# Building the Toeplitz operand on chip: dividing the row shifts among Pool, ScalarE and VectorE, and ordering the Pool instructions

A Trainium2 kernel in raw Bass, reviewed for correctness before it was run.

## The reference

~~~python
import numpy as np
import jax
import jax.numpy as jnp
def _softmax(x, axis=-1):
    return jax.nn.softmax(x, axis=axis)
def _gelu(x):
    return jax.nn.gelu(x, approximate=True)
def _silu(x):
    return jax.nn.silu(x)
def _sigmoid(x):
    return jax.nn.sigmoid(x)
def _layernorm(x, axis=-1, eps=1e-05):
    m = jnp.mean(x, axis=axis, keepdims=True)
    v = jnp.var(x, axis=axis, keepdims=True)
    return (x - m) / jnp.sqrt(v + eps)
def _scatter_add(tgt, idx, src, axis=0):
    return tgt.at[idx].add(src)
def _segment_sum(src, seg, n):
    return jax.ops.segment_sum(src, seg, n)
kernel_name = 'mk_cond_resid_d2_seqx_r2_b08f0a'
def setup_inputs(seed: int=0):
    np.random.seed(seed)
    _w = jnp.asarray
    def _rec_inputs():
        import jax
        import jax.numpy as jnp
        _rk = jax.random.key(seed)
        x = -0.0003929 + 0.9999 * jax.random.normal(jax.random.fold_in(_rk, 1), (128, 128, 512), jnp.float32)
        _lenS = 128 - jax.random.randint(jax.random.fold_in(_rk, 7), (128,), 0, max(1, 128 // 4) + 1, jnp.int32)
        _lenS2 = 128 - jax.random.randint(jax.random.fold_in(_rk, 8), (128,), 0, max(1, 128 // 4) + 1, jnp.int32)
        cond_1024 = 0.00061147 + 0.102565 * jax.random.normal(jax.random.fold_in(_rk, 11), (128, 512), jnp.float32)
        return (x, cond_1024)
    x, cond_1024 = _rec_inputs()
    def _L0_cond_setup():
        import jax, jax.numpy as jnp
        import numpy as np
        key = jax.random.key(seed)
        ks = jax.random.split(key, 8)
        B, L, D, N, K = (4, 2048, 512, 64, 4)
        return {'x': jax.random.normal(ks[0], (B, L, D), dtype=jnp.float32), 'conv_w': jax.random.normal(ks[1], (K, 1, D), dtype=jnp.float32) * 0.1, 'conv_b': jnp.zeros((D,), dtype=jnp.float32), 'Wp': jax.random.normal(ks[2], (D, 2 * N), dtype=jnp.float32) * (1.0 / np.sqrt(D)), 'bp': jnp.zeros((2 * N,), dtype=jnp.float32), 'Ws': jax.random.normal(ks[3], (D, N), dtype=jnp.float32) * (1.0 / np.sqrt(D)), 'bs': jnp.zeros((N,), dtype=jnp.float32), 'A_log': jax.random.normal(ks[4], (N,), dtype=jnp.float32) * 0.02, 'dt_log': jax.random.normal(ks[5], (N,), dtype=jnp.float32) * 0.02, 'Wo': jax.random.normal(ks[6], (N, D), dtype=jnp.float32) * (1.0 / np.sqrt(N)), 'bo': jnp.zeros((D,), dtype=jnp.float32)}
    _L0_cond_all = _L0_cond_setup()
    _L0_cond_in = {k: v for k, v in _L0_cond_all.items() if k in ('conv_b', 'Wp', 'bp', 'Ws', 'bs', 'A_log', 'dt_log', 'Wo', 'bo')}
    del _L0_cond_all
    def _L1_cond_setup():
        import jax, jax.numpy as jnp
        import numpy as np
        N, T, D, H = (128, 256, 512, 512)
        key = jax.random.key(seed)
        k1, k2, k3, k4 = jax.random.split(key, 4)
        x = jax.random.normal(k1, (N, T, D), dtype=jnp.float32)
        h0 = jax.random.normal(k2, (N, H), dtype=jnp.float32)
        Wx = jax.random.normal(k3, (D, H), dtype=jnp.float32) / np.sqrt(D)
        Wh = jax.random.normal(k4, (H, H), dtype=jnp.float32) / np.sqrt(H)
        b = jnp.zeros((H,), dtype=jnp.float32)
        return {'x': x, 'h0': h0, 'Wx': Wx, 'Wh': Wh, 'b': b}
    _L1_cond_all = _L1_cond_setup()
    _L1_cond_in = {k: v for k, v in _L1_cond_all.items() if k in ('Wx', 'Wh', 'b')}
    del _L1_cond_all
    return {'x': x, 'cond_1024': cond_1024, 'L0_cond_conv_b': _L0_cond_in['conv_b'], 'L0_cond_Wp': _L0_cond_in['Wp'], 'L0_cond_bp': _L0_cond_in['bp'], 'L0_cond_Ws': _L0_cond_in['Ws'], 'L0_cond_bs': _L0_cond_in['bs'], 'L0_cond_A_log': _L0_cond_in['A_log'], 'L0_cond_dt_log': _L0_cond_in['dt_log'], 'L0_cond_Wo': _L0_cond_in['Wo'], 'L0_cond_bo': _L0_cond_in['bo'], 'L1_cond_Wx': _L1_cond_in['Wx'], 'L1_cond_Wh': _L1_cond_in['Wh'], 'L1_cond_b': _L1_cond_in['b']}
def reference(x, cond_1024, L0_cond_conv_b, L0_cond_Wp, L0_cond_bp, L0_cond_Ws, L0_cond_bs, L0_cond_A_log, L0_cond_dt_log, L0_cond_Wo, L0_cond_bo, L1_cond_Wx, L1_cond_Wh, L1_cond_b):
    import jax
    import jax.numpy as jnp
    def _L0_cond_ref(x, conv_w, conv_b, Wp, bp, Ws, bs, A_log, dt_log, Wo, bo):
        import jax, jax.numpy as jnp
        import numpy as np
        B, L, D = x.shape
        K = conv_w.shape[0]
        N = Ws.shape[1]
        x_pad = jnp.pad(x, ((0, 0), (K - 1, 0), (0, 0)))
        conv = conv_b + sum((x_pad[:, k:k + L, :] * conv_w[k, 0] for k in range(K)))
        proj = conv @ Wp + bp
        B_t = jax.nn.softplus(proj[..., :N])
        C_t = jnp.tanh(proj[..., N:])
        u = x @ Ws + bs
        A = -jax.nn.softplus(A_log)
        dt = jax.nn.softplus(dt_log)
        decay = 1.0 + dt * A
        def step(state, inputs):
            u_t, b_t, c_t = inputs
            state = decay * state + dt * b_t * u_t
            return (state, c_t * state)
        init = jnp.zeros((B, N), dtype=x.dtype)
        xs = tuple((jnp.swapaxes(a, 0, 1) for a in (u, B_t, C_t)))
        _, ys = jax.lax.scan(step, init, xs, unroll=4)
        y = jnp.swapaxes(ys, 0, 1)
        return y @ Wo + bo
    def _L1_cond_ref(x, h0, Wx, Wh, b):
        import jax, jax.numpy as jnp
        import numpy as np
        N, T, D, H = (128, 256, 512, 512)
        xW = jnp.einsum('ntd,dh->tnh', x, Wx) + b
        def step(h, xw_t):
            h_next = jnp.tanh(h @ Wh + xw_t)
            return (h_next, h_next)
        _, hs = jax.lax.scan(step, h0, xW)
        return jnp.swapaxes(hs, 0, 1)
    x = x + _L0_cond_ref(x, cond_1024[:, None, :], L0_cond_conv_b, L0_cond_Wp, L0_cond_bp, L0_cond_Ws, L0_cond_bs, L0_cond_A_log, L0_cond_dt_log, L0_cond_Wo, L0_cond_bo)
    x = x + _L1_cond_ref(x, cond_1024, L1_cond_Wx, L1_cond_Wh, L1_cond_b)
    return x
_drawn_inputs = setup_inputs
def setup_inputs(seed=0):
    import zlib
    import numpy as np
    out = dict(_drawn_inputs(seed))
    spreads = {'L0_cond_conv_b': (0.0, 0.1),
     'L0_cond_bp': (0.0, 0.1),
     'L0_cond_bs': (0.0, 0.1),
     'L0_cond_bo': (0.0, 0.1),
     'L1_cond_b': (0.0, 0.1)}
    factors = {'L0_cond_A_log': 8.0, 'L0_cond_dt_log': 8.0}
    for name, (base, spread) in spreads.items():
        noise = np.random.default_rng([zlib.crc32(name.encode()), seed]).standard_normal(out[name].shape)
        drawn = base * np.exp(spread * noise) if base else spread * noise
        out[name] = jnp.asarray(drawn.astype(out[name].dtype))
    for name, factor in factors.items():
        out[name] = (out[name] * factor).astype(out[name].dtype)
    return out
~~~

## The kernel before

This version failed with a data race:

~~~text
RaceCondition: Serialization hazard (Pool instruction with Q7 core 6 reading SBUF partitions 96-111 then Pool instruction with Q7 core 0 reading SBUF partitions 96-111): the earlier instruction is Pool instruction #7 and engine Pool is only synchronized with Pool instructions through #5 when the current instruction issues; two Q7 cores both reading, or both writing, the same 16 SBUF partitions at the same time can corrupt data and hang the Pool engine (seen on trn2 hardware). Make the Pool engine wait for the earlier instruction's completion before it issues the current one.
Earlier instruction:
I-335 :  PL TensorScalarAffineSelect out=[dt.float32@ident_set:[[128, 128], [1, 128]]] in=[R[Pool_val_1065353216_336], dt.float32@ident_set:[[128, 128], [1, 128]]] base=0 pattern=[[-1, 128]] channel_multiplier=1 compare_op=AluOpType.not_equal fill_value=nan  update:S[ident_ready]++1
Current instruction:
I-340 :  PL TensorCopy wait:S[t_loaded0]>=16 out=[dt.float32@ring_set+524352:[[8192, 32], [256, 4], [1, 192]]] in=[dt.float32@ring_set+786432:[[8192, 32], [256, 4], [1, 192]]]  update:S[shifted_pool]++1
~~~

~~~python
from contextlib import ExitStack
import concourse.bass as bass
from concourse import mybir
F32 = mybir.dt.float32
F32R = mybir.dt.float32r
U32 = mybir.dt.uint32
ALU = mybir.AluOpType
ACT = mybir.ActivationFunctionType
BATCH = 128
TIME = 128
D = 512
N = 64
P = 128
KC = D // P
RING = 4
SHIFTED = 20
Q = P // 4
CH = 8
PER_BANK = 4
BANKS = P // PER_BANK
G = 4
GROUPS = TIME // G
SOFT_SLOTS = 2
EARLY = 2
LAST = KC - 1
VECTORS = 2 * KC + 5
WP = 3 * N
SLOTS = 4
PAIRS = BANKS // 2
LAG = 2
DMA = 16
def wait(engine, sem, value):
    if not isinstance(value, int) or value > 0:
        engine.wait_ge(sem, value)
def build(nc, x_rev, x_dtb, hankel, h0_t, vectors, Wp, Ws, Wo, Wx, Wh, b, out):
    ctx = ExitStack()
    with ctx:
        def sb(stack, name, shape, dt=F32):
            return stack.enter_context(nc.sbuf_tensor(name, shape, dt))
        def sem(name):
            return ctx.enter_context(nc.semaphore(name))
        bank = [ctx.enter_context(nc.psum_tensor(f"bank{i}", [P, 512], F32)) for i in range(8)]
        CONV = bank[0:4]
        TURN, PROJ = bank[4:6], bank[6:8]
        LAST_TURN, LAST_PROJ = bank[0:2] + bank[7:8], bank[2:5]
        ZB, HB, XB, UB = bank[0:2], bank[2:4], bank[6:8] + bank[4:6], bank[5]
        FIRST_XB = (bank[6], bank[5], bank[6], bank[5])
        bc = sb(ctx, "bc", [P, TIME * BATCH])
        ident = sb(ctx, "ident", [P, P])
        wp_hi = sb(ctx, "wp_hi", [P, LAST, WP], F32R)
        with ExitStack() as unsplit_wp:
            wp_f = sb(unsplit_wp, "wp_f", [P, KC, WP])
        wp_lo = sb(ctx, "wp_lo", [P, LAST, WP], F32R)
        wp_last = sb(ctx, "wp_last", [P, WP])
        with ExitStack() as split:
            turned_hl = sb(split, "turned_hl", [P, 2, 2, 512], F32R)
        turned = sb(ctx, "turned", [P, SLOTS, 512])
        vec = sb(ctx, "vec", [P, VECTORS])
        bo_c, bp_c, bs_c, logs = vec[:, 0:KC], vec[:, KC:KC + 2], vec[0:N, KC + 2:KC + 3], vec[:, KC + 3:KC + 5]
        conv_b = vec[:, KC + 5:]
        rates = sb(ctx, "rates", [P, 4])
        rates_e = sb(ctx, "rates_e", [P, 2])
        ws_hl = sb(ctx, "ws_hl", [P, KC, 2 * N], F32R)
        wx_hi = sb(ctx, "wx_hi", [P, KC, D], F32R)
        wh_hi = sb(ctx, "wh_hi", [P, KC, D], F32R)
        hT_hi = sb(ctx, "hT_hi", [P, KC, BATCH], F32R)
        with ExitStack() as unsplit:
            wx_f = sb(unsplit, "wx_f", [P, KC, D])
            wh_f = sb(unsplit, "wh_f", [P, KC, D])
            h0_f = sb(unsplit, "h0_f", [P, KC, BATCH])
            wo_f = sb(unsplit, "wo_f", [P, D])
            ws_f = sb(unsplit, "ws_f", [P, KC, N])
        wx_lo = sb(ctx, "wx_lo", [P, KC, D], F32R)
        wh_lo = sb(ctx, "wh_lo", [P, KC, D], F32R)
        hT_lo = sb(ctx, "hT_lo", [P, KC, BATCH], F32R)
        wo_lo = sb(ctx, "wo_lo", [P, D], F32R)
        wo_hi = sb(ctx, "wo_hi", [P, D], F32R)
        soft_slots = sb(ctx, "soft_slots", [P, SOFT_SLOTS, 512])
        with ExitStack() as first:
            conv = sb(first, "conv", [P, P, P])
            ring = sb(first, "ring", [P, RING, 2, CH * P])
        x1_f1 = sb(ctx, "x1_f1", [P, KC, G, BATCH])
        u_lo = sb(ctx, "u_lo", [N, G * BATCH])
        u_sum = sb(ctx, "u_sum", [P, G * BATCH])
        v_f = sb(ctx, "v_f", [P, G, BATCH])
        s_f = sb(ctx, "s_f", [P, G, BATCH])
        y_f = sb(ctx, "y_f", [P, G * BATCH])
        y_hl = sb(ctx, "y_hl", [P, G * BATCH], F32R)
        x1_f0 = sb(ctx, "x1_f0", [P, KC, G, BATCH])
        x1_hi = sb(ctx, "x1_hi", [P, KC, G, BATCH], F32R)
        x_f1 = sb(ctx, "x_f1", [P, KC, G, BATCH])
        b_rows = sb(ctx, "b_rows", [P, D])
        z_f = sb(ctx, "z_f", [P, D])
        h_f = sb(ctx, "h_f", [P, D])
        c_f = sb(ctx, "c_f", [P, G * BATCH])
        with ExitStack() as gap:
            sb(gap, "gap", [P, 6, 512])
            x1_lo = sb(gap, "x1_lo", [P, KC, G, BATCH], F32R)
            x_f0 = sb(gap, "x_f0", [P, KC, G, BATCH])
            x_hi = sb(gap, "x_hi", [P, KC, G, BATCH], F32R)
            x_lo = sb(gap, "x_lo", [P, KC, G, BATCH], F32R)
        x_f, x1_f = (x_f0, x_f1), (x1_f0, x1_f1)
        def soft(q):
            return soft_slots[:, q if isinstance(q, int) and q < EARLY else 0]
        def rows_of_b(par):
            return slice(N, P) if par else slice(0, N)
        def rows_of_c(par):
            return rows_of_b(1 - par)
        def f(ap):
            return ap.bitcast(F32)
        def t_part(slot):
            return ring[:, slot, 0].rearrange("p (j l i) -> p j l i", j=CH // 2, i=2)
        def x_part(slot):
            return ring[:, slot, 1].rearrange("p (d b) -> p d b", d=CH)
        def conv_room(c, m):
            if c % 2 == 0:
                return conv[:, bass.ts(m, PER_BANK)]
            return conv[:, :, bass.ts(m, PER_BANK)]
        def conv_out(c, m):
            if c % 2 == 0:
                return CONV[m % 4][:].rearrange("p (d l) -> p d l", d=PER_BANK)
            return CONV[m % 4][:].rearrange("p (d l) -> p l d", d=PER_BANK)
        def conv_at(c, t):
            return conv[:, :, t] if c % 2 == 0 else conv[:, t]
        def turn_bank(c, m):
            return LAST_TURN[m % 3] if c == LAST else TURN[m % 2]
        def proj_bank(c, m):
            return LAST_PROJ[m % 3] if c == LAST else PROJ[m % 2]
        def turned_slot(c, m):
            return turned[:, (BANKS * c + m) % SLOTS]
        t_loaded = [sem(f"t_loaded{i}") for i in range(RING)]
        x_part_loaded = [sem(f"x_part_loaded{i}") for i in range(RING)]
        t_zeroed = sem("t_zeroed")
        shifted_pool = sem("shifted_pool")
        shifted_dve = sem("shifted_dve")
        conv_done = sem("conv_done")
        conv_copied_act = sem("conv_copied_act")
        conv_copied_dve = sem("conv_copied_dve")
        turn_done = sem("turn_done")
        turn_copied = sem("turn_copied")
        turn_rest = sem("turn_rest")
        wp_ready = sem("wp_ready")
        wp_loaded = sem("wp_loaded")
        proj_done = sem("proj_done")
        proj_added = sem("proj_added")
        ident_zero = sem("ident_zero")
        ident_ready = sem("ident_ready")
        vec_loaded = sem("vec_loaded")
        ws_wo_loaded = sem("ws_wo_loaded")
        rate_step = sem("rate_step")
        rate_act = sem("rate_act")
        wo_scaled = sem("wo_scaled")
        wx_loaded = sem("wx_loaded")
        wh_loaded = sem("wh_loaded")
        h0_loaded = sem("h0_loaded")
        b_loaded = sem("b_loaded")
        pool_step = sem("pool_step")
        weights_ready = sem("weights_ready")
        abs_ready = sem("abs_ready")
        exp_ready = sem("exp_ready")
        ln_ready = sem("ln_ready")
        b_ready = sem("b_ready")
        x_loaded = [sem(f"x_loaded{i}") for i in range(2)]
        xhi_ready = sem("xhi_ready")
        xlo_ready = sem("xlo_ready")
        u_done = sem("u_done")
        ulo_ready = sem("ulo_ready")
        usum_ready = sem("usum_ready")
        c_ready = sem("c_ready")
        v_ready = sem("v_ready")
        s_ready = sem("s_ready")
        y_ready = sem("y_ready")
        yhi_ready = sem("yhi_ready")
        ylo_ready = sem("ylo_ready")
        wo_done = sem("wo_done")
        x1_ready = sem("x1_ready")
        x1hi_ready = sem("x1hi_ready")
        x1lo_ready = sem("x1lo_ready")
        z_done = sem("z_done")
        zsum_ready = sem("zsum_ready")
        h_ready = sem("h_ready")
        ht_done = sem("ht_done")
        hthi_ready = sem("hthi_ready")
        htlo_ready = sem("htlo_ready")
        out_ready = sem("out_ready")
        stored = [sem(f"stored{i}") for i in range(2)]
        def groups(engine, body):
            body(0, 0, True, False, EARLY)
            body(1, 1, True, False, EARLY)
            with engine.Fori(1, PAIRS - EARLY) as pair:
                body(2 * pair, 0, False, False, pair + EARLY)
                body(2 * pair + 1, 1, False, False, pair + EARLY)
            for g in range(GROUPS - 2 * EARLY, GROUPS):
                body(g, g % 2, False, g == GROUPS - 1, None)
        def toeplitz(n):
            return bass.AP(hankel.tensor, n * (CH // 2 * 4 * P), [[2, P], [4 * P, CH // 2], [1, 2 * TIME]])
        def toeplitz_low(n):
            return bass.AP(hankel.tensor, n * (CH // 2 * 4 * P) + 2 * (P - Q), [[2, Q], [4 * P, CH // 2], [1, 2 * TIME]])
        def shift_to(slot, q):
            return t_part(slot)[Q * q:Q * (q + 1), :, (3 - q) * Q:P]
        def shift_from(slot, q):
            return t_part(slot)[3 * Q:P, :, 0:(q + 1) * Q]
        block = ctx.enter_context(nc.Block())
        @block.sync
        def _(sp):
            def load_ring(n, slot):
                t_rows = ring[:, slot, 0].rearrange("p (j k) -> p j k", j=CH // 2)
                if n < SHIFTED:
                    sp.dma_start(t_rows[P - Q:P], toeplitz_low(n)).then_inc(t_loaded[slot], DMA)
                else:
                    sp.dma_start(t_rows, toeplitz(n)).then_inc(t_loaded[slot], DMA)
                sp.dma_start(x_part(slot), x_rev[:, bass.ds(n * CH, CH), :]).then_inc(x_part_loaded[slot], DMA)
            for n in range(RING):
                load_ring(n, n)
                if n == 1:
                    sp.dma_start(vec[:], vectors).then_inc(vec_loaded, DMA)
            sp.dma_start(wp_f[:], Wp.rearrange("(c p) n -> p c n", p=P)).then_inc(wp_loaded, DMA)
            for n in range(RING, D // CH):
                sp.wait_ge(conv_done, CH // PER_BANK * (n - RING + 1))
                load_ring(n, n % RING)
                if n == 20:
                    sp.dma_start(wo_f[0:N, :], Wo).then_inc(ws_wo_loaded, DMA)
                    sp.dma_start(ws_f[:], Ws.rearrange("(c p) n -> p c n", p=P)).then_inc(ws_wo_loaded, DMA)
                if n == 24:
                    sp.dma_start(wx_f[:], Wx.rearrange("(c p) n -> p c n", p=P)).then_inc(wx_loaded, DMA)
                if n == 28:
                    sp.dma_start(wh_f[:], Wh.rearrange("(c p) n -> p c n", p=P)).then_inc(wh_loaded, DMA)
                    sp.dma_start(h0_f[:], h0_t.rearrange("(c p) b -> p c b", p=P)).then_inc(h0_loaded, DMA)
            def load_x(g, slot):
                sp.dma_start(x_f[slot][:], x_dtb[:, bass.ds(g * G, G), :].rearrange("(c p) t b -> p c t b", p=P))\
                  .then_inc(x_loaded[slot], DMA)
            sp.wait_ge(conv_done, BANKS * KC - 4)
            load_x(0, 0)
            sp.wait_ge(turn_done, BANKS * LAST + 24)
            load_x(1, 1)
            sp.dma_start(b_rows[:], b.partition_broadcast(P)).then_inc(b_loaded, DMA)
            def stores_and_loads(g, par, first, last, q):
                if not (last or (isinstance(g, int) and g == GROUPS - 2)):
                    sp.wait_ge(x1_ready, KC * (g + 1))
                    load_x(g + 2, par)
                for s in range(0, G, 1 if last else G):
                    n = 1 if last else G
                    sp.wait_ge(out_ready, G * g + s + n)
                    sp.dma_start(out[:, bass.ds(g * G + s, n), :].rearrange("(c p) t b -> p c t b", p=P),
                                 x1_f[par][:, :, s:s + n]).then_inc(stored[par], DMA)
            groups(sp, stores_and_loads)
            sp.wait_ge(stored[0], DMA * (GROUPS // 2))
            sp.wait_ge(stored[1], DMA * (GROUPS // 2 - 1 + G))
        @block.gpsimd
        def _(pool):
            nc.gpsimd.memset(ident[:], 0.0).then_inc(ident_zero, 1)
            pool.wait_ge(ident_zero, 1)
            nc.gpsimd.affine_select(out=ident[:], in_=ident[:], compare_op=ALU.not_equal, fill=1.0, base=0,
                                    pattern=[[-1, P]], channel_multiplier=1).then_inc(ident_ready, 1)
            def shift(n):
                slot = n % RING
                if n < RING:
                    pool.wait_ge(t_zeroed, n + 1)
                pool.wait_ge(t_loaded[slot], DMA * (n // RING + 1))
                for q in (2, 0):
                    nc.gpsimd.tensor_copy(shift_to(slot, q), shift_from(slot, q)).then_inc(shifted_pool, 1)
            for n in range(SHIFTED):
                shift(n)
                if n == 10:
                    pool.wait_ge(wp_loaded, DMA)
                    nc.gpsimd.tensor_copy(wp_hi[:], wp_f[:, 0:LAST]).then_inc(wp_ready, 1)
                if n == 13:
                    pool.wait_ge(wp_ready, 1)
                    nc.gpsimd.tensor_tensor(wp_lo[:], wp_f[:, 0:LAST], f(wp_hi[:]), ALU.subtract).then_inc(wp_ready, 1)
            pool.wait_ge(ws_wo_loaded, 2 * DMA)
            nc.gpsimd.tensor_copy(ws_hl[:, :, 0:N], ws_f[:]).then_inc(pool_step, 1)
            pool.wait_ge(pool_step, 1)
            nc.gpsimd.tensor_tensor(ws_hl[:, :, N:2 * N], ws_f[:], f(ws_hl[:, :, 0:N]), ALU.subtract)\
              .then_inc(weights_ready, 1)
            pool.wait_ge(wo_scaled, 2)
            pool.wait_ge(weights_ready, 1)
            nc.gpsimd.tensor_copy(wo_hi[:], wo_f[:]).then_inc(pool_step, 1)
            pool.wait_ge(pool_step, 2)
            nc.gpsimd.tensor_tensor(wo_lo[:], wo_f[:], f(wo_hi[:]), ALU.subtract).then_inc(weights_ready, 1)
            pool.wait_ge(wx_loaded, DMA)
            nc.gpsimd.tensor_copy(wx_hi[:], wx_f[:]).then_inc(pool_step, 1)
            pool.wait_ge(pool_step, 3)
            nc.gpsimd.tensor_tensor(wx_lo[:], wx_f[:], f(wx_hi[:]), ALU.subtract).then_inc(weights_ready, 1)
            pool.wait_ge(wh_loaded, DMA)
            nc.gpsimd.tensor_copy(wh_hi[:], wh_f[:]).then_inc(pool_step, 1)
            pool.wait_ge(pool_step, 4)
            nc.gpsimd.tensor_tensor(wh_lo[:], wh_f[:], f(wh_hi[:]), ALU.subtract).then_inc(weights_ready, 1)
            pool.wait_ge(h0_loaded, DMA)
            nc.gpsimd.tensor_copy(hT_hi[:], h0_f[:]).then_inc(hthi_ready, 1)
            pool.wait_ge(hthi_ready, 1)
            nc.gpsimd.tensor_tensor(hT_lo[:], h0_f[:], f(hT_hi[:]), ALU.subtract).then_inc(htlo_ready, 1)
            def split_x(g, par):
                pool.wait_ge(x_loaded[par], DMA)
                wait(pool, u_done, g)
                nc.gpsimd.tensor_copy(x_hi[:], x_f[par][:]).then_inc(xhi_ready, 1)
            def x_rest(g, par):
                pool.wait_ge(xhi_ready, g + 1)
                nc.gpsimd.tensor_tensor(x_lo[:], x_f[par][:], f(x_hi[:]), ALU.subtract).then_inc(xlo_ready, 1)
            def x1_rest(g, par, chunks=range(KC)):
                for c in chunks:
                    pool.wait_ge(x1hi_ready, KC * g + c + 1)
                    nc.gpsimd.tensor_tensor(x1_lo[:, c], x1_f[par][:, c], f(x1_hi[:, c]), ALU.subtract)\
                      .then_inc(x1lo_ready, 1)
            pool.wait_ge(conv_done, BANKS * KC - 2)
            split_x(0, 0)
            pool.wait_ge(conv_done, BANKS * KC)
            x_rest(0, 0)
            x1_rest(0, 0)
            split_x(1, 1)
            x_rest(1, 1)
            with pool.Fori(0, GROUPS // 2 - 1) as pair:
                for g, par in ((2 * pair + 1, 1), (2 * pair + 2, 0)):
                    x1_rest(g, par)
                    x_rest(g + 1, 1 - par)
            x1_rest(GROUPS - 1, 1)
        @block.scalar
        def _(act):
            nc.scalar.preload_act_table_set("natural_log_exp_and_others")
            act.wait_ge(rate_step, 1)
            nc.scalar.activation(rates_e[:], rates[:, 0:2], ACT.Exp).then_inc(rate_act, 1)
            act.wait_ge(rate_act, 1)
            nc.scalar.activation(rates[:, 2:4], rates_e[:], ACT.Ln, bias=1.0).then_inc(rate_act, 1)
            def copy_conv(c, m):
                act.wait_ge(conv_done, BANKS * c + m + 1)
                nc.scalar.copy(conv_room(c, m), conv_out(c, m))\
                  .then_inc(conv_copied_act, 1)
            def copy_turned(c, m):
                act.wait_ge(turn_done, BANKS * c + m + 1)
                out = turned_slot(c, m) if c == LAST else turned_hl[:, 0, m % 2]
                nc.scalar.activation(out, turn_bank(c, m)[:], ACT.Identity, bias=conv_b[:, c:c + 1])\
                  .then_inc(turn_copied, 1)
            act.wait_ge(vec_loaded, DMA)
            for m in range(0, BANKS, 2):
                copy_conv(0, m)
            for c in range(KC - 1):
                for m in range(BANKS):
                    copy_turned(c, m)
                    copy_conv(c + 1, m)
            nc.scalar.preload_act_table_set("exp_and_others")
            def u_copy(g):
                act.wait_ge(u_done, g + 1)
                nc.scalar.copy(u_lo[:], UB[N:P, :]).then_inc(ulo_ready, 1)
            def tanh_c(g, par):
                wait(act, y_ready, g)
                cols = bass.ds(g * (G * BATCH), G * BATCH)
                nc.scalar.activation(c_f[N:P, :], bc[rows_of_c(par), cols], ACT.Tanh).then_inc(c_ready, 1)
            def soft_exp(q):
                act.wait_ge(abs_ready, 2 * q + 2)
                nc.scalar.activation(soft(q), soft(q), ACT.Exp, scale=-1.0).then_inc(exp_ready, 1)
            def soft_ln(q):
                act.wait_ge(exp_ready, q + 1)
                nc.scalar.activation(soft(q), soft(q), ACT.Ln, bias=1.0).then_inc(ln_ready, 1)
            def split_x(g, par):
                act.wait_ge(x_loaded[par], DMA * ((g - par) // 2 + 1) if isinstance(g, int) else (g - par) * (DMA // 2) + DMA)
                wait(act, u_done, g)
                nc.scalar.copy(x_hi[:], x_f[par][:]).then_inc(xhi_ready, 1)
            def y_copy(g):
                act.wait_ge(y_ready, g + 1)
                wait(act, wo_done, KC * g)
                nc.scalar.copy(y_hl[N:P, :], y_f[N:P, :]).then_inc(yhi_ready, 1)
            def x1_copy(g, par, chunks=range(KC)):
                for c in chunks:
                    act.wait_ge(x1_ready, KC * g + c + 1)
                    nc.scalar.copy(x1_hi[:, c], x1_f[par][:, c]).then_inc(x1hi_ready, 1)
            for m in range(BANKS):
                copy_turned(LAST, m)
                if m == 3:
                    act.wait_ge(proj_added, BANKS * LAST + 1)
                    c_0 = bc[rows_of_c(0), 0:G * BATCH]
                    nc.scalar.activation(c_0, c_0, ACT.Tanh).then_inc(c_ready, 1)
                    nc.scalar.preload_act_table_set("natural_log_exp_and_others")
                if m in (5, 7):
                    soft_exp((m - 5) // 2)
                if m in (6, 8):
                    soft_ln((m - 6) // 2)
                if m == 8:
                    nc.scalar.preload_act_table_set("exp_and_others")
                if m == 9:
                    u_copy(0)
                if m == 15:
                    y_copy(0)
                if m in (20, 21, 24, 25):
                    x1_copy(0, 0, ((20, 21, 24, 25).index(m),))
            def steps(g, par, first, last, q):
                for s in range(G):
                    t = g * G + s
                    act.wait_ge(zsum_ready, t + 1)
                    nc.scalar.activation(h_f[:], z_f[:], ACT.Tanh).then_inc(h_ready, 1)
                    if s == 2 and not last:
                        y_copy(g + 1)
                    act.wait_ge(ht_done, t + 1)
                    nc.scalar.copy(hT_hi[:], HB[s % 2][:].rearrange("p (c b) -> p c b", c=KC)).then_inc(hthi_ready, 1)
                    if last:
                        continue
                    if q is not None and par == 0 and s == 3:
                        nc.scalar.preload_act_table_set("natural_log_exp_and_others")
                        soft_ln(q)
                        nc.scalar.preload_act_table_set("exp_and_others")
                    if s == 0:
                        u_copy(g + 1)
                        tanh_c(g + 1, 1 - par)
                        if q is not None and par == 0:
                            soft_exp(q)
                    if s == 2:
                        x1_copy(g + 1, 1 - par)
                    if s == 1 and not (isinstance(g, int) and g == GROUPS - 2):
                        split_x(g + 2, par)
            groups(act, steps)
        @block.vector
        def _(dve):
            for slot in range(RING):
                nc.vector.memset(t_part(slot)[0:3 * Q, :, 0:3 * Q], 0.0).then_inc(t_zeroed, 1)
            def shift(n):
                slot = n % RING
                if n < RING:
                    dve.wait_ge(t_zeroed, n + 1)
                dve.wait_ge(t_loaded[slot], DMA * (n // RING + 1))
                nc.vector.tensor_copy(shift_to(slot, 1), shift_from(slot, 1)).then_inc(shifted_dve, 1)
            shift(0)
            shift(1)
            dve.wait_ge(vec_loaded, DMA)
            nc.vector.scalar_tensor_tensor(out=rates[:, 0:2], in0=logs, scalar=-1.0, in1=logs, op0=ALU.mult, op1=ALU.min)\
              .then_inc(rate_step, 1)
            dve.wait_ge(rate_act, 2)
            nc.vector.scalar_tensor_tensor(out=rates_e[:], in0=logs, scalar=0.0, in1=rates[:, 2:4], op0=ALU.max, op1=ALU.add)\
              .then_inc(rate_step, 1)
            dve.wait_ge(rate_step, 2)
            nc.vector.tensor_tensor(rates[:, 0:1], rates_e[:, 0:1], rates_e[:, 1:2], ALU.mult).then_inc(rate_step, 1)
            dve.wait_ge(rate_step, 3)
            nc.vector.tensor_scalar(rates[:, 1:2], rates[:, 0:1], -1.0, 1.0, ALU.mult, ALU.add).then_inc(rate_step, 1)
            decay = rates[N:P, 1:2]
            def copy_conv(c, m):
                dve.wait_ge(conv_done, BANKS * c + m + 1)
                nc.vector.tensor_copy(conv_room(c, m), conv_out(c, m))\
                  .then_inc(conv_copied_dve, 1)
            def add_proj(c, m):
                dve.wait_ge(proj_done, BANKS * c + m + 1)
                cols = bass.ts(m, 512)
                if c == 0:
                    nc.vector.tensor_scalar(bc[:, cols], proj_bank(c, m)[:], bp_c[:, m % 2:m % 2 + 1], None, ALU.add)\
                      .then_inc(proj_added, 1)
                else:
                    nc.vector.tensor_tensor(bc[:, cols], proj_bank(c, m)[:], bc[:, cols], ALU.add).then_inc(proj_added, 1)
            def turn_rest_of(c, m):
                dve.wait_ge(turn_copied, BANKS * c + m + 1)
                nc.vector.scalar_tensor_tensor(out=turned_hl[:, 1, m % 2], in0=turn_bank(c, m)[:], scalar=conv_b[:, c:c + 1],
                                               in1=f(turned_hl[:, 0, m % 2]), op0=ALU.add, op1=ALU.subtract)\
                  .then_inc(turn_rest, 1)
            for m in range(1, BANKS, 2):
                shift(m // 2 + 2)
                copy_conv(0, m)
            for n in range(BANKS // 2 + 2, SHIFTED):
                shift(n)
            for c in range(KC - 1):
                for m in range(BANKS):
                    turn_rest_of(c, m)
                    if m > 0:
                        add_proj(c, m - 1)
                add_proj(c, BANKS - 1)
                if c == 1:
                    dve.wait_ge(ws_wo_loaded, 2 * DMA)
                    nc.vector.tensor_scalar(wo_f[N:P, :], wo_f[0:N, :], rates_e[0:N, 1:2], None, ALU.mult)\
                      .then_inc(wo_scaled, 1)
                    dve.wait_ge(wo_scaled, 1)
                    nc.vector.tensor_scalar(wo_f[0:N, :], wo_f[0:N, :], rates_e[0:N, 1:2], None, ALU.mult)\
                      .then_inc(wo_scaled, 1)
            def soft_abs(q, par):
                rows = rows_of_b(par)
                nc.vector.tensor_scalar(soft(q)[rows, :].bitcast(U32), bc[rows, bass.ds((2 * q + par) * 512, 512)].bitcast(U32),
                                        0x7fffffff, None, ALU.bitwise_and).then_inc(abs_ready, 1)
            def soft_sum(q, par):
                dve.wait_ge(ln_ready, q + 1)
                rows = rows_of_b(par)
                v = bc[rows, bass.ds((2 * q + par) * 512, 512)]
                nc.vector.scalar_tensor_tensor(out=v, in0=v, scalar=0.0, in1=soft(q)[rows, :], op0=ALU.max, op1=ALU.add)\
                  .then_inc(b_ready, 1)
            def u_to_v(g, par):
                dve.wait_ge(ulo_ready, g + 1)
                rows = rows_of_b(par)
                nc.vector.scalar_tensor_tensor(out=u_sum[rows, :], in0=UB[0:N, :], scalar=bs_c, in1=u_lo[:],
                                               op0=ALU.add, op1=ALU.add).then_inc(usum_ready, 1)
                dve.wait_ge(usum_ready, g + 1)
                cols = bass.ds(g * (G * BATCH), G * BATCH)
                nc.vector.tensor_tensor(v_f[N:P].rearrange("p t b -> p (t b)"), u_sum[rows, :], bc[rows, cols], ALU.mult)\
                  .then_inc(v_ready, 1)
                dve.wait_ge(v_ready, g + 1)
            def state(g, s):
                if isinstance(g, int) and g == 0 and s == 0:
                    nc.vector.tensor_copy(s_f[N:P, 0], v_f[N:P, 0]).then_inc(s_ready, 1)
                else:
                    dve.wait_ge(s_ready, G * g + s)
                    nc.vector.scalar_tensor_tensor(out=s_f[N:P, s], in0=s_f[N:P, (s - 1) % G], scalar=decay,
                                                   in1=v_f[N:P, s], op0=ALU.mult, op1=ALU.add).then_inc(s_ready, 1)
            def state_to_y(g):
                dve.wait_ge(s_ready, G * (g + 1))
                dve.wait_ge(c_ready, g + 1)
                c = bc[rows_of_c(0), 0:G * BATCH] if isinstance(g, int) and g == 0 else c_f[N:P, :]
                nc.vector.tensor_tensor(y_f[N:P, :], s_f[N:P].rearrange("p t b -> p (t b)"), c, ALU.mult)\
                  .then_inc(y_ready, 1)
            def y_rest(g):
                dve.wait_ge(yhi_ready, g + 1)
                nc.vector.tensor_tensor(y_hl[0:N, :], y_f[N:P, :], f(y_hl[N:P, :]), ALU.subtract).then_inc(ylo_ready, 1)
            def x1_sum(g, par, chunks):
                if 0 in chunks:
                    if isinstance(g, int):
                        wait(dve, stored[par], DMA * ((g - par) // 2))
                    else:
                        dve.wait_ge(stored[par], (g - par) * (DMA // 2))
                banks = FIRST_XB if isinstance(g, int) and g == 0 else XB
                for c in chunks:
                    dve.wait_ge(wo_done, KC * g + c + 1)
                    nc.vector.scalar_tensor_tensor(out=x1_f[par][:, c].rearrange("p t b -> p (t b)"), in0=banks[c][:],
                                                   scalar=bo_c[:, c:c + 1],
                                                   in1=x_f[par][:, c].rearrange("p t b -> p (t b)"),
                                                   op0=ALU.add, op1=ALU.add).then_inc(x1_ready, 1)
            summed = {6: (0, 0), 7: (0, 1), 8: (1, 0), 10: (1, 1)}
            for m in range(BANKS):
                add_proj(LAST, m)
                if m < 2 * EARLY:
                    dve.wait_ge(proj_added, BANKS * LAST + m + 1)
                    soft_abs(m // 2, m % 2)
                if m in summed:
                    soft_sum(*summed[m])
                if m == 9:
                    dve.wait_ge(b_ready, 1)
                    u_to_v(0, 0)
                if m in (10, 11):
                    state(0, 2 * (m - 10))
                    state(0, 2 * (m - 10) + 1)
                if m == 12:
                    state_to_y(0)
                if m == 14:
                    y_rest(0)
                if m in (17, 18, 21, 22):
                    x1_sum(0, 0, ((17, 18, 21, 22).index(m),))
            dve.wait_ge(b_loaded, DMA)
            def steps(g, par, first, last, q):
                for s in range(G):
                    t = g * G + s
                    turned_h = HB[s % 2][:].rearrange("p (c b) -> p c b", c=KC)
                    dve.wait_ge(z_done, t + 1)
                    nc.vector.tensor_tensor(z_f[:], ZB[s % 2][:], b_rows[:], ALU.add).then_inc(zsum_ready, 1)
                    if s == 2 and not last:
                        y_rest(g + 1)
                    if q is not None and s == 0 and par == 0:
                        soft_abs(q, 0)
                        soft_abs(q, 1)
                    if q is not None and s < 2 and par == 1:
                        soft_sum(q, s)
                    dve.wait_ge(hthi_ready, t + 2)
                    nc.vector.tensor_tensor(hT_lo[:], turned_h, f(hT_hi[:]), ALU.subtract).then_inc(htlo_ready, 1)
                    if s == 2 and not last:
                        x1_sum(g + 1, 1 - par, range(0, 2))
                    nc.vector.tensor_tensor(x1_f[par][:, :, s, :], turned_h, x1_f[par][:, :, s, :], ALU.add)\
                      .then_inc(out_ready, 1)
                    if last:
                        continue
                    if s == 0:
                        u_to_v(g + 1, 1 - par)
                        state(g + 1, 0)
                        state(g + 1, 1)
                    if s == 1:
                        state(g + 1, 2)
                        state(g + 1, 3)
                        state_to_y(g + 1)
                    if s == 2:
                        x1_sum(g + 1, 1 - par, range(2, KC))
            groups(dve, steps)
        @block.tensor
        def _(pe):
            pe.wait_ge(ident_ready, 1)
            def convolution(c, m):
                for d in range(PER_BANK * m, PER_BANK * (m + 1)):
                    n = P // CH * c + d // CH
                    slot = n % RING
                    if d % CH == 0:
                        pe.wait_ge(t_loaded[slot], DMA * (n // RING + 1))
                        if n < SHIFTED:
                            pe.wait_ge(shifted_pool, 2 * (n + 1))
                            pe.wait_ge(shifted_dve, n + 1)
                        pe.wait_ge(x_part_loaded[slot], DMA * (n // RING + 1))
                    if d % PER_BANK == 0 and m >= 4:
                        if c > 0:
                            pe.wait_ge(conv_copied_act, BANKS // 2 + BANKS * (c - 1) + m - 3)
                        elif m % 2 == 0:
                            pe.wait_ge(conv_copied_act, (m - 4) // 2 + 1)
                        else:
                            pe.wait_ge(conv_copied_dve, (m - 4) // 2 + 1)
                    mm = nc.tensor.matmul(CONV[m % 4][:, bass.ts(d % PER_BANK, TIME)], x_part(slot)[:, d % CH],
                                          t_part(slot)[:, d % CH // 2, :, d % 2], start=True, stop=True)
                mm.then_inc(conv_done, 1)
            def turn(c, m):
                if m == 0:
                    pe.wait_ge(conv_copied_act, BANKS // 2 + BANKS * c)
                    pe.wait_ge(conv_copied_dve, BANKS // 2)
                if c == LAST:
                    pe.wait_ge(turn_copied, BANKS * c + m - 2)
                    if m == 2:
                        pe.wait_ge(proj_added, BANKS * c)
                wait(pe, turn_rest, min(BANKS * c + m - 1, BANKS * LAST))
                for i in range(PER_BANK):
                    mm = nc.tensor.transpose(turn_bank(c, m)[:, bass.ts(i, P)], conv_at(c, m * PER_BANK + i), ident[:])
                mm.then_inc(turn_done, 1)
            def project(c, n):
                out, cols = proj_bank(c, n)[:], slice(n % 2 * N, n % 2 * N + P)
                wait(pe, proj_added, BANKS * c + n - (2 if c == LAST else 1))
                if c == LAST:
                    pe.wait_ge(turn_copied, BANKS * c + n + 1)
                    nc.tensor.matmul(out, wp_f[:, c, cols], turned_slot(c, n), start=True, stop=True).then_inc(proj_done, 1)
                    return
                hi, lo = turned_hl[:, 0, n % 2], turned_hl[:, 1, n % 2]
                pe.wait_ge(turn_copied, BANKS * c + n + 1)
                nc.tensor.matmul(out, wp_hi[:, c, cols], hi, start=True, stop=False)
                nc.tensor.matmul(out, wp_lo[:, c, cols], hi, start=False, stop=False)
                pe.wait_ge(turn_rest, BANKS * c + n + 1)
                nc.tensor.matmul(out, wp_hi[:, c, cols], lo, start=False, stop=True).then_inc(proj_done, 1)
            for m in range(BANKS):
                convolution(0, m)
            pe.wait_ge(wp_loaded, DMA)
            pe.wait_ge(wp_ready, 2)
            for c in range(KC - 1):
                for m in range(BANKS):
                    turn(c, m)
                    convolution(c + 1, m)
                    if m > 0:
                        project(c, m - 1)
                project(c, BANKS - 1)
            def u_first(g):
                pe.wait_ge(xhi_ready, g + 1)
                wait(pe, x1_ready, KC * g)
                for k in range(KC):
                    nc.tensor.matmul(UB[:], ws_hl[:, k], x_hi[:, k], start=(k == 0), stop=False)
            def u_second(g):
                pe.wait_ge(xlo_ready, g + 1)
                for k in range(KC):
                    mm = nc.tensor.matmul(UB[:], ws_hl[:, k], x_lo[:, k], start=False, stop=(k == KC - 1))
                mm.then_inc(u_done, 1)
            def wo_product(g, banks, chunks):
                pe.wait_ge(yhi_ready, g + 1)
                pe.wait_ge(ylo_ready, g + 1)
                for c in chunks:
                    nc.tensor.matmul(banks[c][:], wo_hi[:, bass.ts(c, P)], y_hl[:], start=True, stop=False)
                    nc.tensor.matmul(banks[c][:], wo_lo[:, bass.ts(c, P)], y_hl[:], start=False, stop=True)\
                      .then_inc(wo_done, 1)
            def z_first(s, after=None):
                z = ZB[s % 2][:]
                for k in range(KC):
                    if after is not None:
                        pe.wait_ge(x1hi_ready, after + k + 1)
                    nc.tensor.matmul(z, x1_hi[:, k, s], wx_hi[:, k], start=(k == 0), stop=False)
                    nc.tensor.matmul(z, x1_hi[:, k, s], wx_lo[:, k], start=False, stop=False)
            def z_second(s, stop=False):
                z = ZB[s % 2][:]
                for k in range(KC):
                    mm = nc.tensor.matmul(z, x1_lo[:, k, s], wx_hi[:, k], start=False, stop=stop and k == KC - 1)
                return mm
            def z_recur(t, s, stop=True):
                z = ZB[s % 2][:]
                pe.wait_ge(hthi_ready, t + 1)
                for k in range(KC):
                    nc.tensor.matmul(z, hT_hi[:, k], wh_hi[:, k], start=False, stop=False)
                    nc.tensor.matmul(z, hT_hi[:, k], wh_lo[:, k], start=False, stop=False)
                pe.wait_ge(htlo_ready, t + 1)
                for k in range(KC):
                    mm = nc.tensor.matmul(z, hT_lo[:, k], wh_hi[:, k], start=False, stop=stop and k == KC - 1)
                return mm
            for m in range(BANKS + LAG):
                if m < BANKS:
                    turn(LAST, m)
                if m == 8:
                    pe.wait_ge(weights_ready, 2)
                    u_first(0)
                    u_second(0)
                if m >= LAG:
                    project(LAST, m - LAG)
                if m == 17:
                    wo_product(0, FIRST_XB, range(0, 2))
                if m == 21:
                    pe.wait_ge(x1_ready, 2)
                    wo_product(0, FIRST_XB, range(2, KC))
                if m == BANKS:
                    pe.wait_ge(weights_ready, 4)
                    pe.wait_ge(turn_copied, BANKS * KC)
                    z_first(0, after=0)
            z_recur(0, 0, stop=False)
            pe.wait_ge(x1lo_ready, KC)
            z_second(0, stop=True).then_inc(z_done, 1)
            def steps(g, par, first, last, q):
                for s in range(G):
                    t = g * G + s
                    end = last and s == G - 1
                    ahead = (s + 1) % G
                    if not end:
                        z_first(ahead, after=KC * (g + 1) if ahead == 0 else None)
                    pe.wait_ge(h_ready, t + 1)
                    for k in range(KC):
                        mm = nc.tensor.transpose(HB[s % 2][:, bass.ts(k, P)], h_f[:, bass.ts(k, P)], ident[:])
                    mm.then_inc(ht_done, 1)
                    if end:
                        continue
                    if s == 0 and not last:
                        if first and par == 0:
                            u_first(1)
                        u_second(g + 1)
                    if s == 3 and not (isinstance(g, int) and g == GROUPS - 2):
                        u_first(g + 2)
                    if ahead == 0:
                        pe.wait_ge(x1lo_ready, KC * (g + 2))
                    z_second(ahead)
                    if s == 2 and not last:
                        wo_product(g + 1, XB, range(KC))
                    z_recur(t + 1, ahead).then_inc(z_done, 1)
            groups(pe, steps)
def kernel(**inputs):
    import numpy as np
    import concourse.bacc as bacc
    from concourse.bass_utils import run_bass_kernel_spmd
    x = np.asarray(inputs["x"])
    cond = np.asarray(inputs["cond_1024"])
    zeros = np.zeros((D, TIME - 1), cond.dtype)
    Wp, bp, bo = (np.asarray(inputs[name]) for name in ("L0_cond_Wp", "L0_cond_bp", "L0_cond_bo"))
    other = np.r_[N:P, 0:N]
    def halves(a):
        return np.concatenate([a, a], axis=0)
    arrays = {
        "x_rev": x.transpose(1, 2, 0)[::-1],
        "x_dtb": x.transpose(2, 1, 0),
        "hankel": np.concatenate([zeros, cond[::-1].T, zeros[:, :1]], axis=1).reshape(D // 2, 2, 2 * P).swapaxes(1, 2),
        "h0_t": cond.T,
        "vectors": np.concatenate([bo.reshape(KC, P).T, np.stack([bp, bp[other]], axis=1),
                                   np.stack([halves(inputs[name]) for name in
                                             ("L0_cond_bs", "L0_cond_A_log", "L0_cond_dt_log")], axis=1),
                                   np.asarray(inputs["L0_cond_conv_b"]).reshape(KC, P).T], axis=1),
        "Wp": np.concatenate([Wp, Wp[:, 0:N]], axis=1),
        "Ws": inputs["L0_cond_Ws"],
        "Wo": inputs["L0_cond_Wo"],
        "Wx": inputs["L1_cond_Wx"],
        "Wh": inputs["L1_cond_Wh"],
        "b": inputs["L1_cond_b"],
    }
    arrays = {name: np.ascontiguousarray(a) for name, a in arrays.items()}
    nc = bacc.Bacc("TRN2", target_bir_lowering=False, num_devices=1, dynamic_dma_scratch_size=1024)
    args = {
        name: nc.dram_tensor(name, a.shape, mybir.dt.from_np(a.dtype), kind="ExternalInput").ap()
        for name, a in arrays.items()
    }
    out = nc.dram_tensor("out", (D, TIME, BATCH), F32, kind="ExternalOutput").ap()
    build(nc, **args, out=out)
    result = run_bass_kernel_spmd(nc, [arrays], core_ids=[0])
    return result.results[0]["out"].transpose(2, 1, 0)
~~~

## The change

For the first 20 chunks only the lowest 32 rows of each Toeplitz tile are loaded. The other three 32-row blocks are made on chip by copying those rows with a column offset over a zeroed background. The change gives each block its own engine (Pool block 2, VectorE block 1, ScalarE block 0). Every Pool shift, the two Pool `wp` splits between the shifts and the first `ws_hl` copy after them now wait for the Pool instructions before them, so that two Q7 cores never work on the same partitions at once. The last two shifts on VectorE and ScalarE are placed inside the first turn pass, just ahead of the convolutions that need them.

~~~diff
--- before.py
+++ after.py
@@ -132,8 +132,9 @@
         x_part_loaded = [sem(f"x_part_loaded{i}") for i in range(RING)]
         t_zeroed = sem("t_zeroed")
         shifted_pool = sem("shifted_pool")
         shifted_dve = sem("shifted_dve")
+        shifted_act = sem("shifted_act")
         conv_done = sem("conv_done")
         conv_copied_act = sem("conv_copied_act")
         conv_copied_dve = sem("conv_copied_dve")
         turn_done = sem("turn_done")
@@ -255,19 +256,25 @@
             def shift(n):
                 slot = n % RING
                 if n < RING:
                     pool.wait_ge(t_zeroed, n + 1)
+                pool.wait_ge(ident_ready, 1)
+                wait(pool, shifted_pool, n)
+                if n > 10:
+                    pool.wait_ge(wp_ready, 2 if n > 13 else 1)
                 pool.wait_ge(t_loaded[slot], DMA * (n // RING + 1))
-                for q in (2, 0):
-                    nc.gpsimd.tensor_copy(shift_to(slot, q), shift_from(slot, q)).then_inc(shifted_pool, 1)
+                nc.gpsimd.tensor_copy(shift_to(slot, 2), shift_from(slot, 2)).then_inc(shifted_pool, 1)
             for n in range(SHIFTED):
                 shift(n)
                 if n == 10:
                     pool.wait_ge(wp_loaded, DMA)
+                    pool.wait_ge(shifted_pool, n + 1)
                     nc.gpsimd.tensor_copy(wp_hi[:], wp_f[:, 0:LAST]).then_inc(wp_ready, 1)
                 if n == 13:
                     pool.wait_ge(wp_ready, 1)
+                    pool.wait_ge(shifted_pool, n + 1)
                     nc.gpsimd.tensor_tensor(wp_lo[:], wp_f[:, 0:LAST], f(wp_hi[:]), ALU.subtract).then_inc(wp_ready, 1)
+            pool.wait_ge(shifted_pool, SHIFTED)
             pool.wait_ge(ws_wo_loaded, 2 * DMA)
             nc.gpsimd.tensor_copy(ws_hl[:, :, 0:N], ws_f[:]).then_inc(pool_step, 1)
             pool.wait_ge(pool_step, 1)
             nc.gpsimd.tensor_tensor(ws_hl[:, :, N:2 * N], ws_f[:], f(ws_hl[:, :, 0:N]), ALU.subtract)\
@@ -315,8 +322,16 @@
             x1_rest(GROUPS - 1, 1)
         @block.scalar
         def _(act):
             nc.scalar.preload_act_table_set("natural_log_exp_and_others")
+            def shift(n):
+                slot = n % RING
+                if n < RING:
+                    act.wait_ge(t_zeroed, n + 1)
+                act.wait_ge(t_loaded[slot], DMA * (n // RING + 1))
+                nc.scalar.copy(shift_to(slot, 0), shift_from(slot, 0)).then_inc(shifted_act, 1)
+            shift(0)
+            shift(1)
             act.wait_ge(rate_step, 1)
             nc.scalar.activation(rates_e[:], rates[:, 0:2], ACT.Exp).then_inc(rate_act, 1)
             act.wait_ge(rate_act, 1)
             nc.scalar.activation(rates[:, 2:4], rates_e[:], ACT.Ln, bias=1.0).then_inc(rate_act, 1)
@@ -330,12 +345,15 @@
                 nc.scalar.activation(out, turn_bank(c, m)[:], ACT.Identity, bias=conv_b[:, c:c + 1])\
                   .then_inc(turn_copied, 1)
             act.wait_ge(vec_loaded, DMA)
             for m in range(0, BANKS, 2):
+                shift(m // 2 + 2)
                 copy_conv(0, m)
             for c in range(KC - 1):
                 for m in range(BANKS):
                     copy_turned(c, m)
+                    if c == 0 and m % 2 == 0 and m // 2 + BANKS // 2 + 2 < SHIFTED:
+                        shift(m // 2 + BANKS // 2 + 2)
                     copy_conv(c + 1, m)
             nc.scalar.preload_act_table_set("exp_and_others")
             def u_copy(g):
                 act.wait_ge(u_done, g + 1)
@@ -448,13 +466,13 @@
                   .then_inc(turn_rest, 1)
             for m in range(1, BANKS, 2):
                 shift(m // 2 + 2)
                 copy_conv(0, m)
-            for n in range(BANKS // 2 + 2, SHIFTED):
-                shift(n)
             for c in range(KC - 1):
                 for m in range(BANKS):
                     turn_rest_of(c, m)
+                    if c == 0 and m % 2 == 0 and m // 2 + BANKS // 2 + 2 < SHIFTED:
+                        shift(m // 2 + BANKS // 2 + 2)
                     if m > 0:
                         add_proj(c, m - 1)
                 add_proj(c, BANKS - 1)
                 if c == 1:
@@ -575,10 +593,11 @@
                     slot = n % RING
                     if d % CH == 0:
                         pe.wait_ge(t_loaded[slot], DMA * (n // RING + 1))
                         if n < SHIFTED:
-                            pe.wait_ge(shifted_pool, 2 * (n + 1))
+                            pe.wait_ge(shifted_pool, n + 1)
                             pe.wait_ge(shifted_dve, n + 1)
+                            pe.wait_ge(shifted_act, n + 1)
                         pe.wait_ge(x_part_loaded[slot], DMA * (n // RING + 1))
                     if d % PER_BANK == 0 and m >= 4:
                         if c > 0:
                             pe.wait_ge(conv_copied_act, BANKS // 2 + BANKS * (c - 1) + m - 3)
~~~

## The check

The check is the build for the chip, then a run in the instruction-level simulator with its race detector on. The run must end, and the outputs must be finite and agree with the reference within bounds. The ways it can end:

A. it passes
B. a data race: two accesses to the same memory (SBUF, PSUM or DRAM) that nothing orders, a PSUM bank conflict among them
C. a semaphore race: a wait that different increments can meet, or an increment or clear that is not ordered with a wait and can change what the wait sees
D. deadlock or hang: instructions wait on each other for ever, whether the build finds the cycle, the simulator stops, or the run times out
E. NaN or inf turns up in an output or on the way
F. wrong values: finite, but they differ from the reference by more than the check allows
G. a read of memory that was never written or still holds another tile's data, or an access out of bounds
H. the build refuses the kernel: no space, an operand or instruction that the hardware rules do not allow, or a check of the builder such as low-precision accumulation
I. the chip stops the program with an error

## The review, before the run

**Pool ordering, the reported hazard.** Each shift now waits on `ident_ready` 1 and `shifted_pool` n. From n = 11 it also waits on `wp_ready` 1, and from n = 14 on `wp_ready` 2.
- The 128-partition `wp_hi` copy after shift 10 waits for `shifted_pool` 11. `wp_lo` after shift 13 waits for 14.
- The first `ws_hl` copy waits for `shifted_pool` 20, and `wp_ready` 2 has been met by then.
- So every pair of a 32-partition shift and a 128-partition instruction has a wait between it. Later Pool work all spans partitions 0–127, so each core keeps its own partitions.
- Inside one shift, 32 rows are read at 96 and written at 64, with no overlap between cores.

**Counts.** Pool now increments `shifted_pool` once per shift, and PE waits for `n + 1`; the old factor 2 is gone. ScalarE shifts 0 and 1, then `m // 2 + 2` for even m (2..17), then 18 and 19 at c = 0, m = 0 and 2. That is 20 increments in order. VectorE gives the same 20. The guard `m // 2 + 18 < SHIFTED` stops at m = 4.

**Ring slots.** The writers are the SP load (rows 96–127), the memset and three shifts; the readers are PE and the three shifts, which read rows 96–127.
- PE waits for `t_loaded` and all three shift counters.
- The load of chunk n waits for `conv_done` ≥ 2(n−3), which means PE has finished chunk n−4, and PE had waited for that chunk's shifts. That covers shift reads before the next DMA.
- The next shift waits for that load, so it also follows PE's old reads.
- `t_loaded` cannot be overfilled, since the next load on a slot needs all three shifts of the current one.
- The zeros reach PE through VectorE's own `t_zeroed` wait followed by `shifted_dve`.

**Deadlock.** ScalarE's shift(k) comes at m = 2(k−2), after copying bank 2(k−3), which needs `conv_done` 2k−5. Load k needs only 2k−6.
- Convolution m = 2k needs shift k and copy 2(k−2), both reachable.
- Loads 18 and 19 need `conv_done` 30 and 32, so the first pass is enough.
- PE first needs shift 18 at `convolution(1, 4)` and 19 at `convolution(1, 6)`. ScalarE and VectorE reach them after turns 0 and 2, which PE issues earlier.
- At the start, ScalarE waits for `rate_step` 1 only after shifts 0 and 1. VectorE reaches it after its memsets, shifts 0 and 1, and `vec_loaded`, none of which needs ScalarE.

**Values and coverage.** T[p, l] = H[p + l].
- Row 32q + r at column l equals row 96 + r at l − 32(3−q), which matches `shift_to` and `shift_from`; both have (q+1)·32 columns.
- Columns below 32(3−q) index H at 126 or less, all zero.
- The memset covers rows 0–95, columns 0–95, and the shifts fill the rest, so nothing is unwritten.
- `toeplitz_low` reaches element 510 of 512 in a pair. The copies are fp32 to fp32.

**Reuse after the ring.** `x1_lo`, `x_f0`, `x_hi` and `x_lo` land on slots 0 to 3. `x_f0` waits for `conv_done` 124, `x_hi` for 126, and `x_lo` and `x1_lo` for 128, matching last chunks 61, 62, 63 and 60. `x_f1` and `b_rows` cover conv rows 72–91 and wait for last-pass turns through 23, which covers row 95.

**PSUM.** The convolution, turn and projection bank waits are unchanged, and moving shifts 18 and 19 removes no wait on a bank. Each convolution bank's readers are still counted.

**Build.** The new ScalarE copy starts at partition 96 in and 0 out, with 32 rows and two free dimensions after merging. No SBUF is added; the total is about 225 KB per partition and fits. One semaphore is added.

**Least trust.** The steady-state part, with its runtime loops, follows the point where the earlier run stopped, so that run did not exercise it. The `x1_lo`, `x1_hi`, `UB` and `y_hl` reuse checks traced there hold. A second Pool serialization pair would be the likeliest surprise, but none was found.

Chances: A 0.81, B 0.07, C 0.02, D 0.03, E 0.01, F 0.03, G 0.01, H 0.02, I 0.00.

Forecast: A

## The result

The version passed the check.

## Why

**Pool against Pool.** The earlier run decides this place. Its message names the `affine_select` on `ident`, with Q7 core 6 reading partitions 96–111, and then a `TensorCopy`, with Q7 core 0 reading the same partitions. The copy waits on `t_loaded0`, reads from offset 786432 = 96 · 8192 and writes from 524352 = 64 · 8192 + 64, so it is block 2 of `shift(0)`. The new `pool.wait_ge(ident_ready, 1)` stands between exactly these two.

The same geometry returns wherever a 32-partition shift meets a 128-partition split, and each meeting now has a wait:

- Shift 10 to `wp_hi`, and shift 13 to `wp_lo`: `pool.wait_ge(shifted_pool, n + 1)`.
- `wp_hi` to shift 11, and `wp_lo` to shift 14: `pool.wait_ge(wp_ready, 2 if n > 13 else 1)`.
- Shift 19 to `ws_hl`: `pool.wait_ge(shifted_pool, SHIFTED)`.

Dropping one of these should leave a pair like the reported one (not run). Waits before the 128-partition instructions alone would have left the return to shifts 11 and 14 open.

**Counters.** Pool went from two increments per chunk to one, and PE went from `2 * (n + 1)` to `n + 1`. Had the factor stayed, PE's waits would have run up to 40 against a final 20, and shift 1 would have had to finish before chunk 0 could be used. PE would have stopped for good at chunk 3, which asks for 8: that count needs shift 7, and the load of chunk 7 waits for `conv_done` 8, which chunk 3 itself completes.

ScalarE gives `shifted_act` 2 + 16 + 2 = 20 increments, in chunk order. If the guard `m // 2 + BANKS // 2 + 2 < SHIFTED` had stopped after one trip, PE would have waited for ever for `shifted_act` 20.

**Placement in ScalarE's queue.** PE's `convolution(1, 4)` needs chunk 18, and `convolution(1, 6)` needs chunk 19. ScalarE makes them at m = 0 and m = 2 of the first turn pass, behind `copy_turned(0, 0)` and `copy_turned(0, 2)`. PE issues those turns before the convolutions in question. Loads 18 and 19 need only `conv_done` 30 and 32, which the first convolution pass gives. A shift placed behind the copy of its own convolution's result, or of a later one, would have closed a cycle.

**Slot reuse.** The load of chunk n waits for `conv_done` ≥ 2(n − 3), so PE has finished chunk n − 4. PE had waited for all three shift counters of that chunk. Without `pe.wait_ge(shifted_act, n + 1)`, PE could read block 0 of chunks 0 and 1 unwritten, and nothing would order ScalarE's read of rows 96–127 of those chunks before the next load on the slot. From chunk 2 on, the order would rest on PE's `conv_copied_act` waits and the place of each shift ahead of those copies in ScalarE's queue.

**Coverage.** The memset fills rows 0–95, columns 0–95. Blocks 2, 1 and 0 then write from columns 32, 64 and 96. Blocks 2 and 1 overwrite zeroed columns, so their `t_zeroed` wait matters. Block 0 writes only columns 96–127, which the memset does not touch. PE learns of the zeros through VectorE's `shifted_dve`.

**Room.** With the reused regions counted once, the buffers reach about 225,100 bytes per partition. Active SBUF is 229,376 bytes, and the build reserves 1024 for DMA scratch.

**Not settled.** There is one failing and one passing run, and they differ in several things. No run keeps block 0 on Pool with the new waits, and none drops `wait(pool, shifted_pool, n)`. Two successive shifts use the same partitions from the same start, so by the wording of the message that wait may be more than is needed.

## On a chip

The pass shows that the detector's Q7 rule is met, but it does not measure Pool on silicon; the message says the hazard was seen on trn2 hardware, and the Trainium skill's "GPSIMD Engine Reference" says that consecutive Pool instructions are no barrier between cores. The skill's "ScalarE: Activation LUTs" gives `Exp` and `Tanh` each its own error budget. Nothing shown is a chip run.

## The review in hindsight

The forecast of A was right. The deciding step was to go beyond the reported pair and list every meeting of a 32-partition shift with a 128-partition Pool instruction in both directions: "`wp_hi` copy after shift 10 waits for `shifted_pool` 11", "From n = 11 it also waits on `wp_ready` 1". The count of 20 ScalarE increments and the queue positions of shifts 18 and 19 closed the second risk, a hang from the new engine's share.

Two spots were thin. The review named the steady-state loops as least trusted and then closed them with "reuse checks traced there hold", quoting no wait for `x1_lo`, `x1_hi`, `UB` or `y_hl`. The room claim gave a total of about 225 KB and "fits" without the limit beside it. Both conclusions stood, but a reader cannot redo the first one from the text.

## What to carry to other kernels

Program order on Pool does not order its Q7 cores against each other. When work moves from one engine to another, recount every threshold on the old semaphore, and check that the new engine's queue reaches each piece before the consumer needs it.
